# Two-layer decoder with cross-attention, butterfly feed-forward and routed experts

A Trainium2 kernel in Tile, and a series of changes to it. Each change is traced through the code, then its result is given.

The kernel keeps one token tile set `xs[b]` per batch in SBUF and carries it through self-attention, cross-attention and feed-forward phases, then through a second layer and routed experts. Each phase opens its own SBUF pool on the right side, while `work` and `const` stay open throughout; PSUM is divided into the tags `s`, `t` and `o`. In the phase `l0_context_ffn` a loop over `(b, i)` steps mixes the cross-attention of one batch with queued `up` and `down` pieces of earlier batches. TensorE follows program order there through `tc.manual_schedule(engines={PE})`; other instructions are ordered by tracked reads and writes of tiles. A tile takes its slot at its first write and gives it back after its last traced access.

## The kernel

This version passes the check below. Parts that the changes do not touch are left out, as marked.

~~~python
from contextlib import ExitStack, contextmanager
from functools import partial
import numpy as np
import concourse.bass as bass
import concourse.tile as tile
from concourse import mybir
from concourse._compat import with_exitstack
from concourse.masks import make_identity
F32 = mybir.dt.float32
I32 = mybir.dt.int32
AF = mybir.ActivationFunctionType
ALU = mybir.AluOpType
AX = mybir.AxisListType
PSUM = bass.MemoryType.PSUM
P = 128
S = 512
D = 256
S2 = 64
NT = S // P
KC = D // P
NEG = -1.0e30
LN_EPS = 1e-5
PE = mybir.EngineType.PE
SLOT = 2048
TILES = 2
def _pipeline(units, stages, later=None, pieces=1):
    units = list(units)
    stages = [s if isinstance(s, tuple) else (k, s) for k, s in enumerate(stages)]
    for step in range(len(units) + max(k for k, _ in stages)):
        for k, stage in stages:
            if 0 <= step - k < len(units):
                stage(*units[step - k])
        for _ in range(pieces):
            if later:
                later.pop(0)()
    while later:
        later.pop(0)()
@with_exitstack
def decoder_kernel(ctx: ExitStack, tc: tile.TileContext, a: dict, out: bass.AP):
    nc = tc.nc
    NB = a["x"].shape[0]
    NE = a["mo_w1"].shape[0]
    REGION = NB * S
    ETILES = REGION // P
    DOUBLES, SINGLES = 2 * REGION // (TILES * P), NE - 1
    EARLY = 2 * (REGION - S) // (TILES * P) - (NE - 1)
    ROW = D + NE + 1
    pe, act, dve, pool, sp = nc.tensor, nc.scalar, nc.vector, nc.gpsimd, nc.sync
    const = ctx.enter_context(tc.tile_pool(name="const", bufs=1))
    ring = ctx.enter_context(tc.tile_pool(name="ring", bufs=8))
    work = ctx.enter_context(tc.tile_pool(name="work", bufs=2))
    pp = {}
    @contextmanager
    def psum(name, s, t, o):
        pool_of = partial(tc.tile_pool, space=PSUM, reuse_waits="tile")
        with (
            pool_of(name=f"ps_s{name}", bufs=s) as pp["s"],
            pool_of(name=f"ps_t{name}", bufs=t) as pp["t"],
            pool_of(name=f"ps_o{name}", bufs=o) as pp["o"],
        ):
            pp["one"] = o == 1
            yield
    def phase(name):
        return tc.tile_pool(name=name, bufs=2, side="right", reuse_waits="tile")
    def slot(name):
        return ring.tile([P, SLOT], F32, tag="slot", name=name)
    def s_tile(name):
        return pp["s"].tile([P, 2, 512], F32, tag="s", name=name)
    def t_tile(name):
        return pp["t"].tile([P, 4, P], F32, tag="t", name=name)
    def o_tile(name):
        return pp["o"].tile([P, 512], F32, tag="o", name=name)
    def u_tile(name):
        return t_tile(name).rearrange("p i n -> p (i n)") if pp["one"] else o_tile(name)
    n_evac = [0]
    def evac(dst, src):
        n_evac[0] += 1
        if n_evac[0] % 2:
            dve.tensor_copy(dst, src)
        else:
            act.copy(dst, src)
    ident = const.tile([P, P], F32, name="ident")
    make_identity(nc, ident)
    mhalf = const.tile([P, NT], F32, name="mhalf")
    pool.memset(mhalf, -0.5)
    one = const.tile([1, 1], F32, name="one")
    pool.memset(one, 1.0)
    row16 = const.tile([P, 4], F32, name="row16")
# ... lines 89 to 92 left out
    aug = const.tile([P, 1], F32, name="aug")
    dve.tensor_reduce(aug, row16, AX.X, ALU.add)
    noaug = const.tile([P, 1], F32, name="noaug")
    dve.tensor_scalar(noaug, aug, -1.0, 1.0, ALU.mult, ALU.add)
    xs = [const.tile([P, NT, D], F32, name=f"x{b}") for b in range(NB)]
    def load_x(b):
        sp.dma_start(out=xs[b], in_=a["x"][b].rearrange("(i p) d -> p i d", p=P))
    load_x(0)
    def rows(w):
        return w.rearrange("(c p) n -> p c n", p=P)
# ... lines 103 to 112 left out
    wo0 = const.tile([P, KC, D], F32, name="wo0")
# ... lines 114 to 133 left out
    upb = const.tile([P, 8], F32, name="upb")
    sp.dma_start(out=upb, in_=a["ff_upb"].rearrange("(c p) -> p c", p=P))
    dnb = const.tile([P, D], F32, name="dnb")
    dnb2 = work.tile([P, D], F32, tag="r", name="dnb2", bufs=1)
# ... lines 138 to 140 left out
    bo1 = const.tile([P, D], F32, name="bo1")
    sp.dma_start(out=bo1, in_=a["xa_bo"].partition_broadcast(P))
    ctxT = const.tile([P, KC, NB * S2], F32, name="ctxT")
    sp.dma_start(out=ctxT, in_=rows(a["ctxT"]))
    small = const.tile([P, 16], F32, name="small")
    sp.dma_start(out=small, in_=a["small"])
    hmask, rev = small[:, 0:8], small[:, 8:16]
    def transposed(dst, src, width=D):
        for c in range(width // P):
            t = t_tile("tT")
            for i in range(NT):
                pe.transpose(t[:, i, :], src[:, i, c * P : (c + 1) * P], ident)
            evac(dst[:, c, :], t.rearrange("p i n -> p (i n)"))
    def x_transposed(b):
        xT = work.tile([P, KC, S], F32, tag="xT", name="xT")
        transposed(xT, xs[b])
        return xT
    def normed(dst, r, on_act=False, then=None):
        st = work.tile([P, NT, 6], F32, tag="st", name="st")
        mv = work.tile([P, NT, 2], F32, tag="mv", name="mv")
        ve = work.tile([P, NT], F32, tag="ve", name="ve")
        rs = work.tile([P, NT], F32, tag="rs", name="rs")
        for i in range(NT):
            dve.bn_stats(st[:, i, :], r[:, i, :])
            dve.bn_aggr(mv[:, i, :], st[:, i, :])
        dve.tensor_scalar(ve, mv[:, :, 1], LN_EPS, None, ALU.add)
        pool.tensor_tensor(rs, ve, mhalf, ALU.pow)
        def scaling(held=lambda instruction: instruction):
            if on_act:
                dve.scalar_tensor_tensor(ve, mv[:, :, 0], -1.0, rs, ALU.mult, ALU.mult)
            for i in range(NT):
                if on_act:
                    held(
                        act.activation(dst[:, i, :], r[:, i, :], AF.Identity, bias=ve[:, i : i + 1], scale=rs[:, i : i + 1])
                    )
                    continue
                dve.tensor_scalar(
                    dst[:, i, :], r[:, i, :], mv[:, i, 0:1], rs[:, i : i + 1], ALU.subtract, ALU.mult
                )
        if then is None:
            scaling()
        else:
            then.append(scaling)
    def r_tile():
        return work.tile([P, NT, D], F32, tag="r", name="r", bufs=1)
    def project_and_norm(b, lhs, w, n, plus, later=None):
        r = r_tile()
        def piece(i2):
            o = u_tile("o_out").rearrange("p (i n) -> p i n", i=2)
            for j in range(2):
# ... lines 191 to 207 left out
    def p_tile(n=S, bufs=3):
        return ph.tile([P, 2, n], F32, tag="p", name="p", bufs=bufs)
    def pt_tile(bufs=2):
        return ph.tile([P, 2, NT, P], F32, tag="pt", name="pt", bufs=bufs)
    def col(name, n):
        return work.tile([P, n], F32, tag=name, name=name, bufs=4)
    def masked_softmax(s, p, m, n, scale, sums, at):
        nm = col("nm", 2)
        for j in range(2):
# ... lines 217 to 226 left out
        for j in range(2):
# ... lines 228 to 230 left out
            )
    def probs_transposed(p, pt, n):
        for j in range(2):
            t = t_tile("tP")
            for k in range(n):
                pe.transpose(t[:, k, :], p[:, j, k * P : (k + 1) * P], ident)
            evac(pt[j], t[:, 0:n, :])
    def butterfly_ops(bfly, bias_row, ahead=4):
        def in_turn(*operands):
            tc.keep_in_program_order(pool.tensor_tensor(*operands))
        def coef(name, k, at, rows_):
            w = bfly.tile([P, 512], F32, tag="coef", name="coef", bufs=ahead + 1)
            sp.dma_start(out=w[0:rows_], in_=a[name][k, at].partition_broadcast(rows_))
            return w
        def stage(name, k, ys, cross):
# ... lines 246 to 248 left out
            for y, rows_, n in ys:
                v = y.rearrange("p c (k two s) -> p c k two s", two=2, s=stride)
                va, vb = [[v[:, c, :, j, :] for c in range(n)] for j in range(2)]
                def temp(name):
                    t = bfly.tile([P, KC, 512], F32, tag=name, name=name, bufs=1)
                    return [t[0:rows_, c].rearrange("p (k s) -> p k s", s=stride) for c in range(n)]
                def scaled_by(dst, src, w, rows_=rows_):
                    in_turn(dst, src, w[0:rows_].rearrange("p (k s) -> p k s", s=stride), ALU.mult)
# ... lines 257 to 263 left out
        def stages():
            row = bias_row.unsqueeze(1)
            for k in range(10):
                yield from stage("ff_upw", k, ((wup, P, KC), (row, 1, 1)), (1, 2))
            for k in reversed(range(10)):
                yield from stage("ff_dnw", k, ((wdnT, P, KC),), (2, 1))
        waiting, coefs, last = [], 0, None
        for fetch, run, mult in stages():
            waiting.append((fetch and fetch(), run, mult))
            coefs += fetch is not None
            while coefs == ahead:
                w, run, mult = waiting.pop(0)
                if w is not None:
                    last, coefs = w, coefs - 1
                run(*([last] if mult else []))
                yield
        for w, run, mult in waiting:
            last = w if w is not None else last
            run(*([last] if mult else []))
            yield
    live = {}
    def qk_tiles():
        q = ph.tile([P, S], F32, tag="q", name="q")
        k = ph.tile([P, S], F32, tag="k", name="k")
        return q, k
    def l0_prepare(b):
        def turn(c):
            if c == 0:
                live["xT", b] = work.tile([P, KC, S], F32, tag="xT", name="xT")
            t = t_tile("tT")
            for i in range(NT):
                pe.transpose(t[:, i, :], xs[b][:, i, c * P : (c + 1) * P], ident)
            act.copy(live["xT", b][:, c, :], t.rearrange("p i n -> p (i n)"))
        def latent():
            xT = live["xT", b]
            latT = work.tile([P, S], F32, tag="lat", name="lat")
            o = t_tile("o_lat").rearrange("p i n -> p (i n)")
            for k in range(KC):
                pe.matmul(o[0:64, :], lhsT=wlat[:, k, :], rhs=xT[:, k, :], start=(k == 0), stop=(k == KC - 1))
            act.copy(latT[0:64, :], o[0:64, :])
            live["lat", b] = latT
# ... lines 305 to 366 left out
    def l0_shift(b, g):
# ... lines 368 to 377 left out
        for name, x, tab in (("kr", k, rise), ("kf", k, fall), ("qf", q, fall), ("qr", q, rise)):
            t = ph.tile([P, S], F32, tag=name, name=name)
# ... lines 380 to 382 left out
    def l0_probs(b, g, kt):
# ... lines 384 to 388 left out
        if kt > 0:
            for s, h, r in heads:
                pe.matmul(s[:, 0 : kt * P], lhsT=kf[r, keys], rhs=qr[r, 0 : kt * P], start=True, stop=True)
        if kt < NT - 1:
            for s, h, r in heads:
                pe.matmul(s[:, (kt + 1) * P : S], lhsT=kr[r, keys], rhs=qf[r, (kt + 1) * P : S], start=True, stop=True)
        for s, h, r in heads:
            pe.transpose(s[:, keys], diag[:, kt, h, :], ident)
        pts = []
        for s in s2:
            pt = ph.tile([P, 2, S], F32, tag="pt", name="pt", bufs=3)
            tc.keep_in_program_order(act.activation(pt, s, AF.Exp, scale=1.0 / 16.0))
            pts.append(pt)
        live["pt", b, g, kt] = pts
    def l0_values(b, g, kt):
        pts = live.pop(("pt", b, g, kt))
        if kt == 0:
            live["o", b, g] = o_tile("o_pv")
# ... lines 407 to 416 left out
        if kt == NT - 1:
            oT = ph.tile([P, S], F32, tag="oT", name="oT", bufs=1)
            act.copy(oT, live.pop(("o", b, g)))
            live["oT", b, g] = oT
            del live["st", b, g], live["diag", b, g]
    def l0_finish(b, g):
        if g == 0:
            live["att", b] = work.tile([P, NT, D], F32, tag="att", name="att")
        oT, att = live.pop(("oT", b, g)), live["att", b]
        t = t_tile("tO")
        for i in range(NT):
# ... lines 428 to 431 left out
        dve.tensor_tensor(
            att[:, :, g * 64 : (g + 1) * 64].rearrange("p i (h n) -> p i h n", h=4),
            t[:, :, :, 0:16],
            rsum.unsqueeze(3).to_broadcast([P, NT, 4, 16]),
            ALU.mult,
        )
    def l0_output(b):
        made = {}
        def turn(c):
            if c == 0:
                if b == NB - 1:
                    made["aT"] = work.tile([P, KC, S], F32, tag="xT", name="aT")
                else:
                    made["aT"] = ph.tile([P, KC, S], F32, tag="aT", name="aT", bufs=1)
            aT = made["aT"]
            t = t_tile("tT")
            for i in range(NT):
                pe.transpose(t[:, i, :], live["att", b][:, i, c * P : (c + 1) * P], ident)
            act.copy(aT[:, c, :], t.rearrange("p i n -> p (i n)"))
        def product(i2):
            if i2 == 0:
                made["r"] = r_tile()
            aT, r = made["aT"], made["r"]
            o = t_tile("o_out").rearrange("p (j i) n -> p j (i n)", j=2)
            for j in range(2):
                i = 2 * i2 + j
                for c in range(KC):
                    pe.matmul(
                        o[:, j, :], lhsT=aT[:, c, i * P : (i + 1) * P], rhs=wo0[:, c, :], start=(c == 0), stop=(c == KC - 1)
                    )
            dve.tensor_tensor(r[:, 2 * i2 : 2 * i2 + 2, :], o, xs[b][:, 2 * i2 : 2 * i2 + 2, :], ALU.add)
            if i2 == 1:
                normed(xs[b], r, on_act=True, then=None if b == NB - 1 else scalings)
        return [partial(turn, 0), partial(turn, 1), partial(product, 0), partial(product, 1)]
    with tc.tile_pool(name="bfly", bufs=1, side="right") as bfly, phase("l0_self") as ph, psum("a", 3, 1, 1):
        vaug = [ph.tile([P, NT, 288], F32, name=f"vaug{n}", bufs=1) for n in range(2)]
        mneg = ph.tile([P, NT, P], F32, name="mneg", bufs=1)
        pool.memset(mneg, 0.0)
        for n in range(2):
            pool.memset(vaug[n], 1.0)
        scored = slot("scored").rearrange("p (h n) -> p h n", h=4)
        diags = [slot(f"diag{i}").rearrange("p (i h n) -> p i h n", i=NT, h=4) for i in range(2)]
        bias_row = bfly.tile([1, 1024], F32, name="bias_row")
        sp.dma_start(out=bias_row, in_=a["ff_bexp"].rearrange("(o n) -> o n", o=1))
        butterfly = butterfly_ops(bfly, bias_row)
        units = [(b, g) for b in range(NB) for g in range(4)]
        later, scalings = [], []
        with tc.manual_schedule(engines={PE}):
            turn0, turn1, latent, values = l0_prepare(0)
            turn0()
# ... lines 482 to 484 left out
            for c in range(KC):
                for k in range(KC):
# ... lines 487 to 492 left out
                    )
            act.copy(wlat.rearrange("p c n -> p (c n)"), o[:, 0 : KC * 64])
            latent()
            l0_project(*units[0])
            between = [values, partial(l0_project, *units[1])]
            for i in range(NT):
                l0_maxima(*units[0], i)
# ... lines 500 to 505 left out
        for n, (b, g) in enumerate(units):
            maxima = [(*units[n + 2], i) for i in range(NT)] if n + 2 < len(units) else []
            if n == 0:
                maxima = [(*units[1], i) for i in range(2, NT)] + maxima
            if g == 0 and b + 1 < NB:
                later.extend(l0_prepare(b + 1))
            for kt in range(NT):
                l0_probs(b, g, kt)
                if kt:
                    l0_values(b, g, kt - 1)
                elif n:
                    l0_values(*units[n - 1], NT - 1)
                for _ in range(-(-len(maxima) // (NT - kt))):
                    l0_maxima(*maxima.pop(0))
                if kt == 1 and n + 1 < len(units):
# ... lines 521 to 558 left out
    def weights_of_layer_1():
        sp.dma_start(out=wqT, in_=rows(a["at_wqT"]))
        sp.dma_start(out=wkdT, in_=rows(a["at_wkdT"]))
        sp.dma_start(out=wkuT, in_=a["at_wkuT"])
        sp.dma_start(out=wvuT, in_=a["at_wvuT"])
        sp.dma_start(out=cs[:, 0, :], in_=a["rope"][0])
        for h in range(0, P, 32):
            sp.dma_start(out=cs[h : h + 32, 1, :], in_=a["rope"][1][h ^ 32 : (h ^ 32) + 32, :])
        sp.dma_start(out=causal, in_=a["causal"])
    def nothing(*_):
        pass
    def turned_x(b):
        xT = work.tile([P, KC, S], F32, tag="xT", name="xT")
        for c in range(KC):
            t = t_tile("tT")
            for i in range(NT):
                pe.transpose(t[:, i, :], xs[b][:, i, c * P : (c + 1) * P], ident)
            act.copy(xT[:, c, :], t.rearrange("p i n -> p (i n)"))
        return xT
    def l0x_keys(b):
        bd = ph.tile([P, KC, 8, S2], F32, tag="bd", name="bd")
        for c in range(KC):
            pool.tensor_tensor(
                bd[:, c],
                ctxT[:, c, b * S2 : (b + 1) * S2].unsqueeze(1).to_broadcast([P, 8, S2]),
                hmask.unsqueeze(2).to_broadcast([P, 8, S2]),
                ALU.mult,
            )
        mi = ph.tile([P, NT, S2], I32, tag="mi", name="mi")
        sp.dma_start(out=mi, in_=a["mask"][b].rearrange("(i p) k -> p i k", p=P))
        bias = ph.tile([P, NT, S2], F32, tag="bias", name="bias")
        dve.tensor_scalar(bias, mi, 1.0, 4.0e9, ALU.subtract, ALU.mult)
        live["bd", b], live["bias", b] = bd, bias
    def l0x_scores(b, i):
        xT, bd, bias = live["xT", b], live["bd", b], live["bias", b]
        if i == 0:
            live["sums", b] = ph.tile([P, NT, 16], F32, tag="sums", name="sums")
        ss = [s_tile("s_xs") for _ in range(2)]
        for c in range(KC):
            for r in range(4):
                quarter = slice(32 * r, 32 * r + 32)
                pe.matmul(
                    ss[r // 2][:, r % 2, c * P : (c + 1) * P],
                    lhsT=xT[quarter, c, i * P : (i + 1) * P],
                    rhs=bd[quarter, c, 2 * r : 2 * r + 2].rearrange("p h k -> p (h k)"),
                    start=True,
                    stop=True,
                )
        p = ph.tile([P, 16, S2], F32, tag="p", name="p")
        mx = col("mx16", 16)
        for j, s in enumerate(ss):
            dve.tensor_tensor(
                p[:, 8 * j : 8 * j + 8].rearrange("p (r h) k -> p r h k", r=2),
                s[:, :, 0 : 2 * P].rearrange("p r (h k) -> p r h k", k=S2),
                bias[:, i, :].unsqueeze(1).unsqueeze(1).to_broadcast([P, 2, 4, S2]),
                ALU.add,
            )
        dve.tensor_reduce(mx, p, AX.X, ALU.max)
        pool.tensor_tensor(p, p, mx.unsqueeze(2).to_broadcast([P, 16, S2]), ALU.subtract)
        act.activation(p, p, AF.Exp, scale=0.25)
        dve.tensor_reduce(live["sums", b][:, i, :], p, AX.X, ALU.add)
        live["p", b, i] = p
    def l0x_transposes(b, i):
        pf = live.pop(("p", b, i)).rearrange("p h k -> p (h k)")
        if i == 0:
            live["pt", b] = ph.tile([P, 8, S], F32, tag="pt", name="pt", bufs=1)
        pt = live["pt", b]
        for c in range(2):
            t = t_tile("tP")
            for h in range(4):
                pe.transpose(t[:, h, :], pf[:, (4 * c + h) * P : (4 * c + h + 1) * P], ident)
            act.copy(pt[:, 4 * c : 4 * c + 4, i * P : (i + 1) * P], t)
    def l0x_values(b):
        pt = live.pop(("pt", b))
        s = s_tile("s_xpv")
        for c in range(KC):
            for r in range(4):
                pe.matmul(
                    s[32 * r : 32 * r + 32, c, :],
                    lhsT=v2[b % 2][:, 4 * c + r, :],
                    rhs=pt[:, 2 * r + c, :],
                    start=True,
                    stop=True,
                )
        oT = ph.tile([P, KC, S], F32, tag="oT", name="oT", bufs=1)
        for c in range(KC):
            act.copy(oT[:, c, :], s[:, c, :])
        live["oT", b] = oT
        if b + 2 < NB:
            l0x_context(b + 2)
    def l0x_context(b):
        for j in range(2):
            sp.dma_start(
                out=v2[b % 2][64 * j : 64 * (j + 1), :, 16 * j : 16 * (j + 1)],
                in_=a["ctx"][b * S2 : (b + 1) * S2, :].rearrange("k (h two n) -> k h two n", two=2, n=16)[:, :, j, :],
            )
    def l0x_back(b):
        oT, sums = live.pop(("oT", b)), live.pop(("sums", b))
        rsum = ph.tile([P, NT, 16], F32, tag="rsum16", name="rsum16")
        for i in range(NT):
            dve.reciprocal(
                rsum[:, i, :].rearrange("p (c r e) -> p c r e", c=KC, r=4),
                sums[:, i, :].rearrange("p (r c e) -> p c r e", c=KC, r=4),
            )
        rx = ph.tile([P, NT, D], F32, tag="rx", name="rx", bufs=1)
        for i2 in range(2):
            t = t_tile("tO")
            for j in range(2):
                i = 2 * i2 + j
                for c in range(KC):
                    pe.transpose(t[:, 2 * j + c, :], oT[:, c, i * P : (i + 1) * P], ident)
            two = slice(2 * i2, 2 * i2 + 2)
            dve.tensor_tensor(
                rx[:, two, :].rearrange("p i (h n) -> p (i h) n", n=16),
                t.rearrange("p i (h n) -> p (i h) n", n=16),
                rsum[:, two, :].rearrange("p i h -> p (i h)").unsqueeze(2).to_broadcast([P, 32, 16]),
                ALU.mult,
            )
            pool.tensor_tensor(rx[:, two, :], rx[:, two, :], xs[b][:, two, :], ALU.add)
        normed(xs[b], rx, on_act=True)
    ups, downs = [], []
    def ffn(b):
        xT = turned_x(b)
        gs = gates[b % 2]
        made = {}
        def up(f2):
            s = s_tile("s_h")
            for j in range(2):
                f = 2 * f2 + j
                for c in range(KC):
                    pe.matmul(
                        s[:, j, :],
                        lhsT=wup[:, c, f * P : (f + 1) * P],
                        rhs=xT[:, c, :],
                        start=(c == 0),
                        stop=(c == KC - 1),
                    )
            for j in range(2):
                f = 2 * f2 + j
                act.activation(gs[f], s[:, j, :], AF.Gelu, bias=upb[:, f : f + 1])
        def down(i):
            if i == 0:
                xb = work.tile([P, NT, D], F32, tag="att", name="xb")
                pool.tensor_tensor(xb, xs[b], dnb.unsqueeze(1).to_broadcast([P, NT, D]), ALU.add)
                made["xb"], made["r"] = xb, r_tile()
            xb, r = made["xb"], made["r"]
            i2, j = i // 2, i % 2
            if j == 0:
                made["o"] = (t_tile("o_out").rearrange("p i n -> p (i n)") if i2 else o_tile("o_out")).rearrange(
                    "p (i n) -> p i n", i=2
                )
            for f in range(8):
                pe.matmul(
                    made["o"][:, j, :],
                    lhsT=gs[f][:, i * P : (i + 1) * P],
                    rhs=wdn[:, f, :],
                    start=(f == 0),
                    stop=(f == 7),
                )
            if j == 0:
                return
            two = slice(2 * i2, 2 * i2 + 2)
            dve.tensor_tensor(r[:, two, :], made["o"], xb[:, two, :], ALU.add)
            if i2 == 1:
                normed(xs[b], r, on_act=True)
        ups.extend(partial(up, f2) for f2 in range(4))
        waiting.append([partial(down, i) for i in range(NT)])
    waiting = []
    with phase("l0_context_ffn") as ph, tc.manual_schedule(engines={PE}):
        v2 = [ph.tile([P, 8, 32], F32, name=f"v2{n}", bufs=1) for n in range(2)]
        for n in range(2):
            pool.memset(v2[n], 0.0)
            l0x_context(n)
        l0x_keys(0)
        live["xT", 0] = turned_x(0)
        more = [slot(f"gate{n}") for n in range(2)]
        few = ph.tile([P, 8, S], F32, name="few", bufs=1)
        gates = [
            [few[:, f, :] for f in range(8)],
            [more[f // 4][:, f % 4 * S : (f % 4 + 1) * S] for f in range(8)],
        ]
        weights_of_layer_1()
        wdn = ph.tile([P, 8, D], F32, tag="wdn", name="wdn", bufs=1)
        def wdn_piece(f):
            t = t_tile("tW")
            for j in range(4):
                pe.transpose(t[:, j, :], wdnT[:, j % 2, (f + j // 2) * P : (f + j // 2 + 1) * P], ident)
            act.copy(wdn[:, f : f + 2, :].rearrange("p f n -> p (f n)"), t.rearrange("p j n -> p (j n)"))
        steps_ = [(b, i) for b in range(NB) for i in range(NT)]
        early = unfinished + [partial(wdn_piece, f) for f in range(0, 8, 2)]
        def one(queue):
            if queue:
                queue.pop(0)()
            elif early:
                early.pop(0)()
        for n in range(len(steps_) + 3):
            b, i = n // NT, n % NT
            if i == 0 and b + 1 < NB:
                l0x_keys(b + 1)
            if n < len(steps_):
                l0x_scores(b, i)
            if 0 < n <= len(steps_):
                l0x_transposes(*steps_[n - 1])
            one(ups)
            if i == 0 and b:
                l0x_values(b - 1)
            if i == 1 and b:
                l0x_back(b - 1)
            if i == 2 and b + 1 < NB:
                live["xT", b + 1] = turned_x(b + 1)
            if i == 3 and waiting and len(waiting) > 1 or (i == 3 and waiting and not ups):
                downs.extend(waiting.pop(0))
            one(downs)
            if i == 2 and b:
                ffn(b - 1)
        while ups or downs or waiting:
            if ups:
                ups.pop(0)()
            if not downs and waiting and (len(waiting) > 1 or not ups):
                downs.extend(waiting.pop(0))
            if downs:
                downs.pop(0)()
    turned = slot("turned").rearrange("p (two j n) -> p two j n", two=2, j=2)
    woT1 = slot("woT1").rearrange("p (c n) -> p c n", c=8)
    sp.dma_start(out=woT1, in_=rows(a["at_woT"]))
    def big_tile(name, bufs=1):
        return ph.tile([P, 8, S], F32, tag="big", name=name, bufs=bufs)
    dram = ctx.enter_context(tc.tile_pool(name="dram", bufs=1, space=bass.MemoryType.DRAM))
    rows_in = dram.tile([NE * REGION, ROW], F32, name="rows_in")
    total = dram.tile([NB * S + P, D], F32, name="total")
    keep = ctx.enter_context(tc.tile_pool(name="routing", bufs=1))
    inumbers = keep.tile([P, NB * NT + NE], I32, name="inumbers")
    numbers = keep.tile([P, NB * NT + NE], F32, name="numbers")
    tokens_at = keep.tile([P, NB * NT + 1], F32, name="tokens_at")
    pool.iota(inumbers[:, 0 : NB * NT + 1], pattern=[[P, NB * NT + 1]], base=0, channel_multiplier=1)
    dve.tensor_copy(tokens_at, inumbers[:, 0 : NB * NT + 1])
    zero = keep.tile([P, ROW], F32, name="zero")
    pool.memset(zero, 0.0)
    dve.tensor_copy(zero[:, D + NE : D + NE + 1], tokens_at[:, NB * NT : NB * NT + 1])
    fills = rows_in.rearrange("(n r p) d -> n p r d", p=P, r=NT)
    for n in range(NE * REGION // (NT * P)):
        sp.dma_start(out=fills[n], in_=zero.unsqueeze(1).to_broadcast([P, NT, ROW]))
    def l1_prepare(b, c):
        cols = slice(c * P, (c + 1) * P)
        def turn():
            live["xT", b] = x_transposed(b)
        def latent():
            xT = live["xT", b]
            latT = work.tile([P, S], F32, tag="lat", name="lat")
            o = u_tile("o_lat")
            for k in range(KC):
                pe.matmul(o, lhsT=wkdT[:, k, :], rhs=xT[:, k, :], start=(k == 0), stop=(k == KC - 1))
            evac(latT, o)
            live["lat", b] = latT
        def q_and_k():
            xT, latT = live["xT", b], live["lat", b]
            s = s_tile("s_q")
            for kc in range(KC):
                pe.matmul(s[:, 0, :], lhsT=wqT[:, kc, cols], rhs=xT[:, kc, :], start=(kc == 0), stop=(kc == KC - 1))
            pe.matmul(s[:, 1, :], lhsT=wkuT[:, cols], rhs=latT, start=True, stop=True)
            qk = ph.tile([P, 2, S], F32, tag="qk", name="qk", bufs=3)
            other = turned[:, c % 2]
            dve.tensor_tensor(qk, s, cs[:, 0, :].unsqueeze(1).to_broadcast([P, 2, S]), ALU.mult)
            dve.tensor_tensor(other, s, cs[:, 1, :].unsqueeze(1).to_broadcast([P, 2, S]), ALU.mult)
            for h in range(0, P, 32):
                g = h ^ 32
                pool.dma_start(out=qk[h : h + 32], in_=other[g : g + 32], accum_op=ALU.add)
            live["qk", b, c] = qk
        def v():
            latT = live["lat", b]
            t = t_tile("t_v")
            for j in range(NT):
                pe.matmul(t[:, j, :], lhsT=latT[:, j * P : (j + 1) * P], rhs=wvuT[:, cols], start=True, stop=True)
            v = ph.tile([P, NT, P], F32, tag="vc", name="vc", bufs=3)
            act.copy(v, t)
            qk = live.pop(("qk", b, c))
            live["qkv", b, c] = qk[:, 0, :], qk[:, 1, :], v
# ... lines 836 to 838 left out
    GROUPS = ((0, 1), (2,), (3,))
    def scaled(p, sums, n):
        rsum = col("rsum", 4)
        dve.reciprocal(rsum[:, 0:2], sums[:, 0:2])
        for j in range(2):
            dve.tensor_scalar(p[:, j, 0:n], p[:, j, 0:n], rsum[:, j : j + 1], None, ALU.mult)
    put_off = []
    def l1_scores(b, c, m):
# ... lines 847 to 849 left out
        p = ph.tile([P, 2, width], F32, tag=f"p{m}", name="p")
# ... lines 851 to 873 left out
    def l1_blocks(m):
        ats = [sum(j + 1 for j in GROUPS[m] if j < i) for i in GROUPS[m]]
        return [
            [(i, at + k) for i, at in zip(GROUPS[m], ats) if k <= i] for k in range(GROUPS[m][-1] + 1)
        ]
    def l1_transposes(b, c, m):
        p = live.pop(("p", b, c, m))
        pt = pt_tile(bufs=3)
        order = [at for block in l1_blocks(m) for _, at in block]
        for j in range(2):
            t = t_tile("tP")
            for n, at in enumerate(order):
                pe.transpose(t[:, n, :], p[:, j, at * P : (at + 1) * P], ident)
            act.copy(pt[:, j, 0 : len(order), :], t[:, 0 : len(order), :])
        live["pt", b, c, m] = pt
    def out_done(b, c, o, w, n, plus, then=None):
        if c == 0:
            live["aT", b] = big_tile("aT")
        aT = live["aT", b]
        evac(aT[:, c, :], o)
        if c == n - 1:
            project_and_norm(b, aT, w, n, plus(), put_off)
            if then:
                then(b)
# ... lines 898 to 915 left out
    BEHIND = (1, 2, 0)
# ... lines 917 to 958 left out
    HALF = (S + S2) // 2
# ... lines 960 to 972 left out
    def l1x_context_values(b):
        o = u_tile("o_v2")
        for kc in range(KC):
            pe.matmul(o, lhsT=ctxT[:, kc, b * S2 : (b + 2) * S2], rhs=wv2[:, kc, :], start=(kc == 0), stop=(kc == KC - 1))
        vx = [ph.tile([P, S], F32, tag=f"vx{n}", name="vx") for n in range(2)]
        evac(vx[0], o)
        for n in range(2):
            sp.dma_start(out=vx[1][S2 * n : S2 * (n + 1)], in_=vx[0][S2 * (1 - n) : S2 * (2 - n)])
        live["vx", b], live["vx", b + 1] = vx, vx[::-1]
    def l1x_share(b):
        live["xT", b] = x_transposed(b)
    def l1x_project(b, c, what):
        xT = live["xT", b]
        cols = slice(c * P, (c + 1) * P)
        if what == 0:
            q = ph.tile([P, S], F32, tag="q", name="q")
            live["qk", b, c] = q, ph.tile([P, S + 2 * S2], F32, tag="k", name="k")
# ... lines 990 to 1011 left out
        v = ph.tile([P, NT, P], F32, tag="vc", name="vc", bufs=3)
        act.copy(v, t)
        live["qkv", b, c] = *live.pop(("qk", b, c)), v
    def l1x_ahead(b, c, i):
        nb, nc_ = (b, c + 1) if c < 3 else (b + 1, 0)
        if i != 1:
            if nb < NB:
                l1x_project(nb, nc_, {0: 0, 2: 1, 3: 2}[i])
        elif b + 1 < NB:
            if c == 1 and b % 2:
                l1x_context_values(b + 1)
            elif c == 2:
                l1x_share(b + 1)
# ... lines 1025 to 1044 left out
    def l1x_transposes(b, c, i):
        p = live.pop(("p", b, c, i)).rearrange("p j n -> p (j n)")
        if i == 0:
            live["pt", b, c] = pts[c % 2], ph.tile([P, S], F32, tag="pt2", name="pt2")
# ... lines 1049 to 1057 left out
    def l1x_values(b, c, k):
# ... lines 1059 to 1074 left out
        def plus():
            xb = work.tile([P, NT, D], F32, tag="att", name="xb")
            pool.tensor_tensor(xb, xs[b], bo1.unsqueeze(1).to_broadcast([P, NT, D]), ALU.add)
            return xb
        out_done(b, c, o, wo1, 4, plus, routed)
    gb = keep.tile([P, 2, KC], F32, name="gb")
    sp.dma_start(out=gb[:, 0, :], in_=a["mo_gamma"].rearrange("(c p) -> p c", p=P))
    sp.dma_start(out=gb[:, 1, :], in_=a["mo_beta"].rearrange("(c p) -> p c", p=P))
    rw = keep.tile([P, KC, NE], F32, name="rw")
    sp.dma_start(out=rw, in_=rows(a["mo_rwT"]))
    ones = keep.tile([P, P], F32, name="ones")
    under = keep.tile([P, P], F32, name="under")
# ... lines 1087 to 1090 left out
    steps = keep.tile([P, ETILES], F32, name="steps")
    region = keep.tile([P, NE], F32, name="region")
    count = keep.tile([P, NE], F32, name="count")
# ... lines 1094 to 1099 left out
    def e_tile(name):
        return work.tile([P, NT, NE], F32, tag=name, name=name, bufs=1)
    def e_col(name):
        return work.tile([P, NT], F32, tag=name, name=name, bufs=1)
    def over_e(c):
        return c.unsqueeze(2).to_broadcast([P, NT, NE])
    def over_i(c):
        return c.unsqueeze(1).to_broadcast([P, NT, NE])
    def route_norm(b):
        z = keep.tile([P, NT, ROW], F32, tag="zr", name="z")
        normed(z[:, :, 0:D], xs[b])
        dve.tensor_scalar(xs[b], xs[b], 2.0, None, ALU.mult)
        sp.dma_start(out=total[b * S : (b + 1) * S, :].rearrange("(i p) d -> p i d", p=P), in_=xs[b])
        live["z", b] = z
    def route_transposes(b):
        z = live["z", b]
        xnT = work.tile([P, KC, S], F32, tag="xT", name="xnT")
# ... lines 1117 to 1148 left out
    def greatest(pick, left):
        top, hit = e_col("top"), e_tile("hit")
        dve.tensor_reduce(top, left, AX.X, ALU.max)
        dve.tensor_tensor(hit, left, over_e(top), ALU.is_equal)
        dve.tensor_tensor(hit, hit, over_i(rev), ALU.mult)
        dve.tensor_reduce(top, hit, AX.X, ALU.max)
        dve.tensor_tensor(pick, over_i(rev), over_e(top), ALU.is_equal)
        return pick
    def route_picks(b):
# ... lines 1158 to 1162 left out
        picked = work.tile([P, NT + 1, NE], F32, tag="both", name="both", bufs=1)
# ... lines 1164 to 1169 left out
    def route_places(b):
# ... lines 1171 to 1182 left out
        for k in range(2):
            dve.tensor_tensor(hit, picks[k], rank, ALU.mult)
            dve.tensor_reduce(place, hit, AX.X, ALU.add)
            row = work.tile([P, NT], I32, tag=f"irow{k}", name="irow", bufs=2)
# ... lines 1187 to 1194 left out
    tables = ctx.enter_context(tc.tile_pool(name="tables", bufs=1))
    def e_vec(name):
        return tables.tile([P, NE], F32, name=name)
    def passed(dst, c, less, every, op):
        at = steps[:, 0 : ETILES : every]
        n = ETILES // every
        grid = tables.tile([P, NE, ETILES], F32, tag="grid", name="grid")[:, :, 0:n]
        dve.tensor_scalar(dst, c, -float(less), None, ALU.add)
        dve.tensor_tensor(grid, dst.unsqueeze(2).to_broadcast([P, NE, n]), at.unsqueeze(1).to_broadcast([P, NE, n]), op)
        dve.tensor_reduce(dst, grid, AX.X, ALU.add)
    def up_to(dst, n):
        t = tables.tile([P, NE, NE], F32, tag="cum", name="cum")
        dve.tensor_tensor(t, rev.unsqueeze(1).to_broadcast([P, NE, NE]), rev.unsqueeze(2).to_broadcast([P, NE, NE]), ALU.is_ge)
        dve.tensor_tensor(t, t, n.unsqueeze(1).to_broadcast([P, NE, NE]), ALU.mult)
        dve.tensor_reduce(dst, t, AX.X, ALU.add)
    def taken(dst, n, cum, limit):
        dve.tensor_tensor(dst, cum, n, ALU.subtract)
        dve.tensor_scalar(dst, dst, float(limit), None, ALU.min)
        dve.scalar_tensor_tensor(dst, cum, float(limit), dst, ALU.min, ALU.subtract)
    def look_up(e, tile_, mine, n, count_of, cum, first, size):
        spread = [P, n, NE]
        off = tables.tile([P, NE], F32, tag="off", name="off")
# ... lines 1217 to 1221 left out
        past = tables.tile([P, EARLY, NE], F32, tag="past", name="past")[:, 0:n]
# ... lines 1223 to 1231 left out
        none = tables.tile([P, EARLY], F32, tag="none", name="none")[:, 0:n]
        dve.tensor_scalar(none, e, NE - 0.5, float(NE * ETILES - TILES), ALU.is_gt, ALU.mult)
        dve.tensor_tensor(tile_, tile_, none, ALU.max)
    def whole_numbers(tab, name):
        dve.tensor_scalar(tab[:, 0, :], tab[:, 0, :], float(NE - 1), None, ALU.min)
        itab = tables.tile([1, 2, tab.shape[2]], I32, name=name)
        dve.tensor_copy(itab, tab[0:1])
        return itab
    tables_rows = ctx.enter_context(tc.tile_pool(name="rows", bufs=1))
    used = e_vec("used")
    mine1 = tables.tile([P, EARLY, NE], F32, name="mine1")
    LATE = DOUBLES - EARLY
    mine2 = tables.tile([P, LATE + SINGLES + 1, NE], F32, name="mine2")
    where = {}
    def early_blocks():
        full, cum = e_vec("full"), e_vec("cum1")
        passed(full, count, TILES * P, TILES, ALU.is_ge)
        up_to(cum, full)
        tab = tables.tile([P, 2, EARLY], F32, name="tab1")
        look_up(tab[:, 0, :], tab[:, 1, :], mine1, EARLY, full, cum, None, TILES)
        taken(used, full, cum, EARLY)
        itab = whole_numbers(tab, "itab1")
        for n in range(EARLY):
            where[n] = itab[:, :, n], mine1[:, n, :], TILES
    def late_blocks():
        tiles, pairs, cum, more = e_vec("tiles"), e_vec("pairs"), e_vec("cum2"), e_vec("more")
        n = LATE + SINGLES + 1
        tab = tables.tile([P, 2, n], F32, name="tab2")
# ... lines 1260 to 1281 left out
    def moe_load(n, into):
        at, _, size = where[n]
        cells = tables.tile([1, 2], I32, tag="cells", name="cells", bufs=8)
# ... lines 1285 to 1289 left out
        xr = into.tile([P, TILES, ROW], F32, tag="xr", name="xr")[:, 0:size]
# ... lines 1291 to 1294 left out
    def moe_pre(n):
        size = where[n][2]
        xr = live["load", n][0]
        xnT = ph.tile([P, KC, TILES * P], F32, tag="xnT", name="xnT")[:, :, 0 : size * P]
# ... lines 1299 to 1310 left out
    def moe_up(n):
# ... lines 1312 to 1314 left out
        h = ph.tile([P, 8, TILES * P], F32, tag="h", name="h").rearrange("p f n -> p (f n)")[:, 0 : 8 * size * P]
# ... lines 1316 to 1331 left out
    def moe_down(n):
# ... lines 1333 to 1345 left out
        wt = ph.tile([P, TILES, NE], F32, tag="wt", name="wt", bufs=2)[:, 0:size]
        share = ph.tile([P, TILES], F32, tag="share", name="share", bufs=2)[:, 0:size]
        to = ph.tile([P, TILES], I32, tag="to", name="to", bufs=4)[:, 0:size]
# ... lines 1349 to 1353 left out
        y = ph.tile([P, TILES, D], F32, tag="y", name="y", bufs=3)
# ... lines 1355 to 1365 left out
    AHEAD = 1
    def routed(b):
        pieces = [partial(f, b) for f in (route_norm, route_transposes, route_odds, route_picks, route_places)]
        if b == NB - 1:
            last_route.extend(pieces[:1] + 2 * [nothing] + pieces[1:])
            return
        product = put_off.pop()
        put_off.extend([lambda: (product(), pieces[0]()), nothing] + pieces[1:])
        if b == NB - 2:
            put_off.append(early_blocks)
            put_off.extend(partial(moe_load, n, tables_rows) for n in range(AHEAD))
# ... lines 1377 to 1388 left out
    xrows = ctx.enter_context(tc.tile_pool(name="xrows", bufs=5, side="right"))
# ... lines 1390 to 1397 left out
    for b in range(NB):
        y = ph.tile([P, NT, D], F32, tag="y_out", name="y_out", bufs=4)
        normed(y, halves[b], on_act=True)
        act.dma_start(out=out[b].rearrange("(p i) d -> p i d", p=P), in_=y)
def _shape_constants():
# ... lines 1403 to 1410 left out
    rope = np.stack([np.tile(cos.T, (2, 1)), np.tile(sin.T, (2, 1))])
# ... lines 1412 to 1418 left out
def _padded_heads(w):
    w = w.reshape(w.shape[0], -1, 16)
    return np.pad(w, ((0, 0), (0, 0), (0, 16))).reshape(w.shape[0], -1)
# ... lines 1422 to 1424 left out
    def maps(w):
        return w.transpose(0, 2, 3, 1).reshape(10, 4, 512)
# ... lines 1427 to 1466 left out
def kernel(**inputs):
# ... lines 1468 to 1471 left out
    for name, v in _arrays(inputs).items():
        arrays[f"in_{name}"] = v
        args[name] = nc.dram_tensor(f"in_{name}", v.shape, mybir.dt.from_np(v.dtype), kind="ExternalInput").ap()
    out = nc.dram_tensor("out_0", arrays["in_x"].shape, F32, kind="ExternalOutput").ap()
# ... lines 1476 to 1480 left out
~~~

## The check

Each version is built for the chip and then run in the instruction-level simulator with its race detector on. The run must end, and the outputs must be finite and agree with the reference within bounds. A version can fail by a data race (a PSUM bank conflict among them), a semaphore race, a deadlock, NaN or inf, wrong values, a read of memory that it has not written, or a refusal by the build. The simulator fills memory that was never written with NaN and refuses most reads of bytes that still belong to an earlier tile. Tile gives a tile its slot at its first write; tiles of one tag take their slots in the order in which the code first writes them, while other ready work may be reordered; a deadlock over slots is found when the kernel is built.

## Change 1, to the kernel above

~~~diff
--- before.py
+++ after.py
@@ -674,13 +674,15 @@
                 rsum[:, two, :].rearrange("p i h -> p (i h)").unsqueeze(2).to_broadcast([P, 32, 16]),
                 ALU.mult,
             )
-            pool.tensor_tensor(rx[:, two, :], rx[:, two, :], xs[b][:, two, :], ALU.add)
-        normed(xs[b], rx, on_act=True)
-    ups, downs = [], []
+            dve.tensor_tensor(rx[:, two, :], rx[:, two, :], xs[b][:, two, :], ALU.add)
+        normed(xs[b], rx, on_act=True, then=backs)
+    ups, downs, backs, ends = [], [], [], []
     def ffn(b):
         xT = turned_x(b)
         gs = gates[b % 2]
         made = {}
+        xb = work.tile([P, NT, D], F32, tag="att", name="xb")
+        pool.tensor_tensor(xb, xs[b], dnb.unsqueeze(1).to_broadcast([P, NT, D]), ALU.add)
         def up(f2):
             s = s_tile("s_h")
             for j in range(2):
@@ -696,18 +698,17 @@
             for j in range(2):
                 f = 2 * f2 + j
                 act.activation(gs[f], s[:, j, :], AF.Gelu, bias=upb[:, f : f + 1])
-        def down(i):
-            if i == 0:
-                xb = work.tile([P, NT, D], F32, tag="att", name="xb")
-                pool.tensor_tensor(xb, xs[b], dnb.unsqueeze(1).to_broadcast([P, NT, D]), ALU.add)
-                made["xb"], made["r"] = xb, r_tile()
-            xb, r = made["xb"], made["r"]
+        def down(n):
+            if n == 0:
+                made["r"] = r_tile()
+            r = made["r"]
+            i, half = n // 2, n % 2
             i2, j = i // 2, i % 2
-            if j == 0:
+            if j == 0 and half == 0:
                 made["o"] = (t_tile("o_out").rearrange("p i n -> p (i n)") if i2 else o_tile("o_out")).rearrange(
                     "p (i n) -> p i n", i=2
                 )
-            for f in range(8):
+            for f in range(4 * half, 4 * half + 4):
                 pe.matmul(
                     made["o"][:, j, :],
                     lhsT=gs[f][:, i * P : (i + 1) * P],
@@ -715,14 +716,14 @@
                     start=(f == 0),
                     stop=(f == 7),
                 )
-            if j == 0:
+            if j == 0 or half == 0:
                 return
             two = slice(2 * i2, 2 * i2 + 2)
             dve.tensor_tensor(r[:, two, :], made["o"], xb[:, two, :], ALU.add)
             if i2 == 1:
-                normed(xs[b], r, on_act=True)
+                normed(xs[b], r, on_act=True, then=ends)
         ups.extend(partial(up, f2) for f2 in range(4))
-        waiting.append([partial(down, i) for i in range(NT)])
+        waiting.append([partial(down, n) for n in range(2 * NT)])
     waiting = []
     with phase("l0_context_ffn") as ph, tc.manual_schedule(engines={PE}):
         v2 = [ph.tile([P, 8, 32], F32, name=f"v2{n}", bufs=1) for n in range(2)]
@@ -751,24 +752,32 @@
                 queue.pop(0)()
             elif early:
                 early.pop(0)()
+        def scale(queue):
+            if queue:
+                queue.pop(0)(tc.keep_in_program_order)
         for n in range(len(steps_) + 3):
             b, i = n // NT, n % NT
-            if i == 0 and b + 1 < NB:
-                l0x_keys(b + 1)
             if n < len(steps_):
                 l0x_scores(b, i)
+            if i == 3 and waiting and (len(waiting) > 1 or not ups):
+                downs.extend(waiting.pop(0))
+            one(downs)
+            one(ups)
+            scale(ends)
             if 0 < n <= len(steps_):
                 l0x_transposes(*steps_[n - 1])
-            one(ups)
             if i == 0 and b:
                 l0x_values(b - 1)
             if i == 1 and b:
                 l0x_back(b - 1)
+            if i == 2 and b:
+                scale(backs)
             if i == 2 and b + 1 < NB:
                 live["xT", b + 1] = turned_x(b + 1)
-            if i == 3 and waiting and len(waiting) > 1 or (i == 3 and waiting and not ups):
-                downs.extend(waiting.pop(0))
-            one(downs)
+            if i == 0 and b + 1 < NB:
+                l0x_keys(b + 1)
+            if downs:
+                downs.pop(0)()
             if i == 2 and b:
                 ffn(b - 1)
         while ups or downs or waiting:
@@ -776,8 +785,11 @@
                 ups.pop(0)()
             if not downs and waiting and (len(waiting) > 1 or not ups):
                 downs.extend(waiting.pop(0))
-            if downs:
-                downs.pop(0)()
+            for _ in range(2):
+                if downs:
+                    downs.pop(0)()
+                scale(ends)
+        scale(ends)
     turned = slot("turned").rearrange("p (two j n) -> p two j n", two=2, j=2)
     woT1 = slot("woT1").rearrange("p (c n) -> p c n", c=8)
     sp.dma_start(out=woT1, in_=rows(a["at_woT"]))
~~~

The change defers the scalings of l0x_back and ffn into backs and ends, computes xb at ffn's call, halves the down pieces and reorders the loop. Two things are to be checked: whether an o_out tile held over several half pieces leaves ps_t slots for the transposes between them, and whether every deferred scaling runs before xs[b] is read and the r slot is rewritten.

The `i2 == 1` o_out is a `t_tile`, first written by piece `n = 4` (step `i == 1`) and read by `n = 7` (step `i == 2`). Between them PE fills two tP and two tO, then two tP and two tT. The passing kernel fills tP and tT between its pieces 2 and 3 on the same in-order PE, so ps_t has at least two slots. Each of these tiles is emptied by `act.copy` or `dve.tensor_tensor`, neither needing later PE work, so the slot beside o_out keeps turning. Only `half == 1` with `j == 1` reads o_out, after `stop=(f == 7)`.

`scale(backs)` at `i == 2` precedes `ffn(b - 1)`, which reads `xs[b - 1]`. Piece 7 fills `ends` at `i == 2`; `scale(ends)` runs at `i == 3`, and the next batch first writes r at its piece 3, one step later. In the drain loop `scale(ends)` follows each piece, so an entry left by the main loop runs after piece 0 and the last batch's runs after its piece 7. Every scaling therefore precedes layer 1's reads of `xs`. The earlier xb fits the two att slots: piece 7 of batch k, its last reader, stands just before `ffn(k + 2)` in the same step.

Verdict: it passes the check.

Result: the version passed the check.

## Change 2, on top of change 1

~~~diff
--- before.py
+++ after.py
@@ -21,6 +21,7 @@
 NEG = -1.0e30
 LN_EPS = 1e-5
 PE = mybir.EngineType.PE
+ALL = {PE, mybir.EngineType.Activation, mybir.EngineType.DVE, mybir.EngineType.Pool}
 SLOT = 2048
 TILES = 2
 def _pipeline(units, stages, later=None, pieces=1):
@@ -615,9 +616,11 @@
             )
         dve.tensor_reduce(mx, p, AX.X, ALU.max)
         pool.tensor_tensor(p, p, mx.unsqueeze(2).to_broadcast([P, 16, S2]), ALU.subtract)
-        act.activation(p, p, AF.Exp, scale=0.25)
-        dve.tensor_reduce(live["sums", b][:, i, :], p, AX.X, ALU.add)
         live["p", b, i] = p
+    def l0x_exps(b, i):
+        act.activation(live["p", b, i], live["p", b, i], AF.Exp, scale=0.25)
+    def l0x_sums(b, i):
+        dve.tensor_reduce(live["sums", b][:, i, :], live["p", b, i], AX.X, ALU.add)
     def l0x_transposes(b, i):
         pf = live.pop(("p", b, i)).rearrange("p h k -> p (h k)")
         if i == 0:
@@ -674,7 +677,7 @@
                 rsum[:, two, :].rearrange("p i h -> p (i h)").unsqueeze(2).to_broadcast([P, 32, 16]),
                 ALU.mult,
             )
-            dve.tensor_tensor(rx[:, two, :], rx[:, two, :], xs[b][:, two, :], ALU.add)
+            pool.tensor_tensor(rx[:, two, :], rx[:, two, :], xs[b][:, two, :], ALU.add)
         normed(xs[b], rx, on_act=True, then=backs)
     ups, downs, backs, ends = [], [], [], []
     def ffn(b):
@@ -721,9 +724,9 @@
             two = slice(2 * i2, 2 * i2 + 2)
             dve.tensor_tensor(r[:, two, :], made["o"], xb[:, two, :], ALU.add)
             if i2 == 1:
-                normed(xs[b], r, on_act=True, then=ends)
+                normed(xs[b], r, on_act=True)
         ups.extend(partial(up, f2) for f2 in range(4))
-        waiting.append([partial(down, n) for n in range(2 * NT)])
+        waiting.append([partial(down, i) for i in range(NT)])
     waiting = []
     with phase("l0_context_ffn") as ph, tc.manual_schedule(engines={PE}):
         v2 = [ph.tile([P, 8, 32], F32, name=f"v2{n}", bufs=1) for n in range(2)]
@@ -754,31 +757,39 @@
                 early.pop(0)()
         def scale(queue):
             if queue:
-                queue.pop(0)(tc.keep_in_program_order)
+                queue.pop(0)()
         for n in range(len(steps_) + 3):
             b, i = n // NT, n % NT
+            first = n == NT
             if n < len(steps_):
                 l0x_scores(b, i)
+            if 0 < n <= len(steps_):
+                l0x_sums(*steps_[n - 1])
             if i == 3 and waiting and (len(waiting) > 1 or not ups):
                 downs.extend(waiting.pop(0))
             one(downs)
-            one(ups)
-            scale(ends)
             if 0 < n <= len(steps_):
                 l0x_transposes(*steps_[n - 1])
+            if i == 1 and b > 1:
+                l0x_back(b - 1)
+            one(ups)
+            if i == 2 and b > 1 or n == NT + 1:
+                scale(backs)
+            if i == 3:
+                scale(ends)
+            if n < len(steps_):
+                l0x_exps(b, i)
             if i == 0 and b:
                 l0x_values(b - 1)
-            if i == 1 and b:
-                l0x_back(b - 1)
-            if i == 2 and b:
-                scale(backs)
+            if first:
+                l0x_back(0)
             if i == 2 and b + 1 < NB:
                 live["xT", b + 1] = turned_x(b + 1)
+            if downs:
+                downs.pop(0)()
             if i == 0 and b + 1 < NB:
                 l0x_keys(b + 1)
-            if downs:
-                downs.pop(0)()
-            if i == 2 and b:
+            if i == 2 and b > 1 or n == NT + 1:
                 ffn(b - 1)
         while ups or downs or waiting:
             if ups:
@@ -788,7 +799,7 @@
             for _ in range(2):
                 if downs:
                     downs.pop(0)()
-                scale(ends)
+            scale(ends)
         scale(ends)
     turned = slot("turned").rearrange("p (two j n) -> p two j n", two=2, j=2)
     woT1 = slot("woT1").rearrange("p (c n) -> p c n", c=8)
~~~

The change splits the exponentials and sums out of l0x_scores, moves l0x_back, the scalings and ffn within the loop, and queues NT down pieces per batch, normed without deferral. Two things are to be checked: whether each p is exponentiated before l0x_sums and l0x_transposes read it, and whether the queued values of n make down cover every row tile, both halves and the final normed.

`l0x_scores` leaves the shifted logits in `live["p", b, i]`, and `l0x_exps(b, i)` is traced later in the same step. `l0x_sums(*steps_[n - 1])` and `l0x_transposes(*steps_[n - 1])` belong to the following step, so both are traced as readers of the exponential's write and wait for it. The p tag has two slots, and the p of two steps earlier has had its last reader before a new one is written. This place holds.

`down(n)` decodes its argument by `i, half = n // 2, n % 2`, so a batch needs n from 0 to 7. The new queue, `[partial(down, i) for i in range(NT)]`, passes only 0 to 3. These give i = 0, 0, 1, 1, and `i2 = i // 2` is 0 each time. Row tiles 2 and 3 are never multiplied, `r[:, 2:4, :]` is never written, and `if i2 == 1:` never lets `normed(xs[b], r, on_act=True)` run.

That call is the only write of the feed-forward result into `xs[b]`. Every batch enters layer 1 with the cross-attention result from `backs`: finite numbers, but the feed-forward block is missing.

Verdict: it gives wrong values.

Result: the version gave wrong values.

~~~text
output 0 (8, 512, 256): relative error 3.320e-01 (under 2e-2 is asked for); farthest at (5, 151, 171): -2.1517906188964844 for 1.2743021249771118
~~~

## Change 3, on top of change 1

~~~diff
--- before.py
+++ after.py
@@ -785,11 +785,8 @@
                 ups.pop(0)()
             if not downs and waiting and (len(waiting) > 1 or not ups):
                 downs.extend(waiting.pop(0))
-            for _ in range(2):
-                if downs:
-                    downs.pop(0)()
-                scale(ends)
-        scale(ends)
+            if downs:
+                downs.pop(0)()
     turned = slot("turned").rearrange("p (two j n) -> p two j n", two=2, j=2)
     woT1 = slot("woT1").rearrange("p (c n) -> p c n", c=8)
     sp.dma_start(out=woT1, in_=rows(a["at_woT"]))
~~~

The change makes the loop that drains ups, downs and waiting pop one down piece per pass, and removes the scale(ends) calls in and after it. Two things are to be checked: whether every scaling that normed appends to ends is run before later code reads xs[b], and whether the single r slot is free of pending readers when the next batch's down writes it.

`ffn(k)` runs at step 4(k + 1) + 2. Its eight pieces enter `downs` at the next block's `i == 3`, when two batches wait, and leave two per step, so piece 7 runs at step 4(k + 3) + 2. For k = NB − 3 that is 4·NB + 2, the last step of the loop. There `scale(ends)` stands before the second `downs.pop(0)()`, so the scaling that piece 7's `normed(xs[b], r, on_act=True, then=ends)` appends is still in `ends` when the loop exits. Batches NB − 2 and NB − 1 are drained wholly by the `while` loop, which adds two more entries. No line from there on pops `ends`, so three scalings are never issued.

For r, a slot is given back after its last traced access. The missing scalings are no traced readers, so after the `bn_stats` reads the next batch's write takes the slot, and nothing blocks.

A scaling is what writes `dst[:, i, :]`, here `xs[b]`. For the last three batches `xs[b]` keeps the cross-attention result, and `x_transposed(b)` in layer 1 reads it. Their outputs are finite and wrong.

Verdict: it gives wrong values.

Result: the version gave wrong values.

~~~text
output 0 (8, 512, 256): relative error 1.842e-01 (under 2e-2 is asked for); farthest at (5, 151, 171): -2.1517906188964844 for 1.2743021249771118
~~~

## Change 4, on top of change 1

~~~diff
--- before.py
+++ after.py
@@ -21,6 +21,7 @@
 NEG = -1.0e30
 LN_EPS = 1e-5
 PE = mybir.EngineType.PE
+ALL = {PE, mybir.EngineType.Activation, mybir.EngineType.DVE, mybir.EngineType.Pool}
 SLOT = 2048
 TILES = 2
 def _pipeline(units, stages, later=None, pieces=1):
@@ -461,7 +462,7 @@
                     )
             dve.tensor_tensor(r[:, 2 * i2 : 2 * i2 + 2, :], o, xs[b][:, 2 * i2 : 2 * i2 + 2, :], ALU.add)
             if i2 == 1:
-                normed(xs[b], r, on_act=True, then=None if b == NB - 1 else scalings)
+                normed(xs[b], r, on_act=True, then=ends if b == NB - 1 else scalings)
         return [partial(turn, 0), partial(turn, 1), partial(product, 0), partial(product, 1)]
     with tc.tile_pool(name="bfly", bufs=1, side="right") as bfly, phase("l0_self") as ph, psum("a", 3, 1, 1):
         vaug = [ph.tile([P, NT, 288], F32, name=f"vaug{n}", bufs=1) for n in range(2)]
@@ -615,9 +616,11 @@
             )
         dve.tensor_reduce(mx, p, AX.X, ALU.max)
         pool.tensor_tensor(p, p, mx.unsqueeze(2).to_broadcast([P, 16, S2]), ALU.subtract)
-        act.activation(p, p, AF.Exp, scale=0.25)
-        dve.tensor_reduce(live["sums", b][:, i, :], p, AX.X, ALU.add)
         live["p", b, i] = p
+    def l0x_exps(b, i):
+        act.activation(live["p", b, i], live["p", b, i], AF.Exp, scale=0.25)
+    def l0x_sums(b, i):
+        dve.tensor_reduce(live["sums", b][:, i, :], live["p", b, i], AX.X, ALU.add)
     def l0x_transposes(b, i):
         pf = live.pop(("p", b, i)).rearrange("p h k -> p (h k)")
         if i == 0:
@@ -674,15 +677,18 @@
                 rsum[:, two, :].rearrange("p i h -> p (i h)").unsqueeze(2).to_broadcast([P, 32, 16]),
                 ALU.mult,
             )
-            dve.tensor_tensor(rx[:, two, :], rx[:, two, :], xs[b][:, two, :], ALU.add)
+            (pool if b else dve).tensor_tensor(rx[:, two, :], rx[:, two, :], xs[b][:, two, :], ALU.add)
         normed(xs[b], rx, on_act=True, then=backs)
-    ups, downs, backs, ends = [], [], [], []
+    ups, downs, backs, ends, pluses = [], [], [], [], []
     def ffn(b):
         xT = turned_x(b)
         gs = gates[b % 2]
         made = {}
-        xb = work.tile([P, NT, D], F32, tag="att", name="xb")
-        pool.tensor_tensor(xb, xs[b], dnb.unsqueeze(1).to_broadcast([P, NT, D]), ALU.add)
+        def more():
+            xb = work.tile([P, NT, D], F32, tag="att", name="xb")
+            pool.tensor_tensor(xb, xs[b], dnb.unsqueeze(1).to_broadcast([P, NT, D]), ALU.add)
+            made["xb"] = xb
+        pluses.append(more)
         def up(f2):
             s = s_tile("s_h")
             for j in range(2):
@@ -701,14 +707,14 @@
         def down(n):
             if n == 0:
                 made["r"] = r_tile()
-            r = made["r"]
+            xb, r = made["xb"], made["r"]
             i, half = n // 2, n % 2
             i2, j = i // 2, i % 2
             if j == 0 and half == 0:
                 made["o"] = (t_tile("o_out").rearrange("p i n -> p (i n)") if i2 else o_tile("o_out")).rearrange(
                     "p (i n) -> p i n", i=2
                 )
-            for f in range(4 * half, 4 * half + 4):
+            for f in range(8):
                 pe.matmul(
                     made["o"][:, j, :],
                     lhsT=gs[f][:, i * P : (i + 1) * P],
@@ -716,7 +722,7 @@
                     start=(f == 0),
                     stop=(f == 7),
                 )
-            if j == 0 or half == 0:
+            if j == 0:
                 return
             two = slice(2 * i2, 2 * i2 + 2)
             dve.tensor_tensor(r[:, two, :], made["o"], xb[:, two, :], ALU.add)
@@ -725,7 +731,7 @@
         ups.extend(partial(up, f2) for f2 in range(4))
         waiting.append([partial(down, n) for n in range(2 * NT)])
     waiting = []
-    with phase("l0_context_ffn") as ph, tc.manual_schedule(engines={PE}):
+    with phase("l0_context_ffn") as ph, tc.manual_schedule(engines=ALL):
         v2 = [ph.tile([P, 8, 32], F32, name=f"v2{n}", bufs=1) for n in range(2)]
         for n in range(2):
             pool.memset(v2[n], 0.0)
@@ -754,33 +760,45 @@
                 early.pop(0)()
         def scale(queue):
             if queue:
-                queue.pop(0)(tc.keep_in_program_order)
+                queue.pop(0)()
         for n in range(len(steps_) + 3):
             b, i = n // NT, n % NT
+            first = n == NT
             if n < len(steps_):
                 l0x_scores(b, i)
+            if 0 < n <= len(steps_):
+                l0x_sums(*steps_[n - 1])
             if i == 3 and waiting and (len(waiting) > 1 or not ups):
                 downs.extend(waiting.pop(0))
             one(downs)
-            one(ups)
-            scale(ends)
             if 0 < n <= len(steps_):
                 l0x_transposes(*steps_[n - 1])
+            if i == 1 and b > 1:
+                l0x_back(b - 1)
+            one(ups)
+            if i == 2 and b > 1 or n == NT + 1:
+                scale(backs)
+            if i == 3:
+                scale(ends)
+            if n < len(steps_):
+                l0x_exps(b, i)
             if i == 0 and b:
                 l0x_values(b - 1)
-            if i == 1 and b:
-                l0x_back(b - 1)
-            if i == 2 and b:
-                scale(backs)
+            if first:
+                l0x_back(0)
             if i == 2 and b + 1 < NB:
                 live["xT", b + 1] = turned_x(b + 1)
+            if downs:
+                downs.pop(0)()
             if i == 0 and b + 1 < NB:
                 l0x_keys(b + 1)
-            if downs:
-                downs.pop(0)()
-            if i == 2 and b:
+            if i == 3 and pluses:
+                pluses.pop(0)()
+            if i == 2 and b > 1 or n == NT + 1:
                 ffn(b - 1)
         while ups or downs or waiting:
+            if pluses:
+                pluses.pop(0)()
             if ups:
                 ups.pop(0)()
             if not downs and waiting and (len(waiting) > 1 or not ups):
@@ -788,7 +806,7 @@
             for _ in range(2):
                 if downs:
                     downs.pop(0)()
-                scale(ends)
+            scale(ends)
         scale(ends)
     turned = slot("turned").rearrange("p (two j n) -> p two j n", two=2, j=2)
     woT1 = slot("woT1").rearrange("p (c n) -> p c n", c=8)
~~~

The change puts four engines in program order, splits out exponentials and sums, moves xb into pluses, defers the last l0_output scaling into ends, and runs all eight f in each down piece. Two things are to be checked: whether the eight pieces per batch leave the right r and normed calls, and whether every scaling in ends precedes the next write of the r slot and reads of xs.

Each piece now runs `for f in range(8)` with its own start and stop, so n = 2i and n = 2i + 1 compute the same columns twice; r receives the same sums again. The return is only `if j == 0:`, however, so pieces 6 and 7, both i = 3, each reach `normed(xs[b], r, on_act=True, then=ends)`. One batch appends two scalings, both reading its r.

Batch 0's pieces start at step 11, two per step, so 6 and 7 run at step 14. In the step loop `scale(ends)` now runs only at `i == 3` and pops one entry: step 15 can issue just one of the two. At step 16 piece 2 of batch 1 (i = 1, j = 1) is the first write of the next r, by `dve.tensor_tensor(r[:, two, :], ...)`. The r tag has `bufs=1`, and batch 0's r stays held until its remaining scaling has read it.

That scaling is issued at step 19 or later, and its activations need `ve` from `dve.scalar_tensor_tensor`. VectorE is in program order, so this instruction stands behind the blocked write: the write waits for the slot, the slot for the scaling, the scaling for the write. The build deadlocks.

Verdict: it deadlocks.

Result: the version deadlocked.

~~~text
DeadlockException: Deadlock detected!
Tile both_20650 (needed by I-20651, InstMemset from kernel.py::1194) is waiting for a slot of tag 'both' (without tag= or offset=, a tile's tag is its name) of pool 'work' (bufs=1); all of that tag's slots are held by both_19821.
Tile mi_8728 (needed by I-8729, InstDMACopy from kernel.py::589) is waiting for a slot of tag 'mi' (without tag= or offset=, a tile's tag is its name) of pool 'l0_context_ffn' (bufs=2); all of that tag's slots are held by mi_8044, mi_8386.
Tile r_7926 (needed by I-7997, InstTensorTensor from kernel.py::728) is waiting for a slot of tag 'r' (without tag= or offset=, a tile's tag is its name) of pool 'work' (bufs=1); all of that tag's slots are held by r_7589.
If the tiles on a line above must be live at the same time, raise bufs= for their tag or give some of them another tag.
[cut]
~~~

## Change 5, on top of change 1

~~~diff
--- before.py
+++ after.py
@@ -21,6 +21,7 @@
 NEG = -1.0e30
 LN_EPS = 1e-5
 PE = mybir.EngineType.PE
+ALL = {PE, mybir.EngineType.Activation, mybir.EngineType.DVE, mybir.EngineType.Pool}
 SLOT = 2048
 TILES = 2
 def _pipeline(units, stages, later=None, pieces=1):
@@ -615,9 +616,11 @@
             )
         dve.tensor_reduce(mx, p, AX.X, ALU.max)
         pool.tensor_tensor(p, p, mx.unsqueeze(2).to_broadcast([P, 16, S2]), ALU.subtract)
-        act.activation(p, p, AF.Exp, scale=0.25)
-        dve.tensor_reduce(live["sums", b][:, i, :], p, AX.X, ALU.add)
         live["p", b, i] = p
+    def l0x_exps(b, i):
+        act.activation(live["p", b, i], live["p", b, i], AF.Exp, scale=0.25)
+    def l0x_sums(b, i):
+        dve.tensor_reduce(live["sums", b][:, i, :], live["p", b, i], AX.X, ALU.add)
     def l0x_transposes(b, i):
         pf = live.pop(("p", b, i)).rearrange("p h k -> p (h k)")
         if i == 0:
@@ -627,7 +630,8 @@
             t = t_tile("tP")
             for h in range(4):
                 pe.transpose(t[:, h, :], pf[:, (4 * c + h) * P : (4 * c + h + 1) * P], ident)
-            act.copy(pt[:, 4 * c : 4 * c + 4, i * P : (i + 1) * P], t)
+            copies.append(partial(act.copy, pt[:, 4 * c : 4 * c + 4, i * P : (i + 1) * P], t))
+    copies = []
     def l0x_values(b):
         pt = live.pop(("pt", b))
         s = s_tile("s_xpv")
@@ -674,7 +678,7 @@
                 rsum[:, two, :].rearrange("p i h -> p (i h)").unsqueeze(2).to_broadcast([P, 32, 16]),
                 ALU.mult,
             )
-            dve.tensor_tensor(rx[:, two, :], rx[:, two, :], xs[b][:, two, :], ALU.add)
+            pool.tensor_tensor(rx[:, two, :], rx[:, two, :], xs[b][:, two, :], ALU.add)
         normed(xs[b], rx, on_act=True, then=backs)
     ups, downs, backs, ends = [], [], [], []
     def ffn(b):
@@ -725,7 +729,7 @@
         ups.extend(partial(up, f2) for f2 in range(4))
         waiting.append([partial(down, n) for n in range(2 * NT)])
     waiting = []
-    with phase("l0_context_ffn") as ph, tc.manual_schedule(engines={PE}):
+    with phase("l0_context_ffn") as ph, tc.manual_schedule(engines=ALL):
         v2 = [ph.tile([P, 8, 32], F32, name=f"v2{n}", bufs=1) for n in range(2)]
         for n in range(2):
             pool.memset(v2[n], 0.0)
@@ -754,31 +758,44 @@
                 early.pop(0)()
         def scale(queue):
             if queue:
-                queue.pop(0)(tc.keep_in_program_order)
+                queue.pop(0)()
         for n in range(len(steps_) + 3):
             b, i = n // NT, n % NT
+            first = n == NT
             if n < len(steps_):
                 l0x_scores(b, i)
+            if 0 < n <= len(steps_):
+                l0x_sums(*steps_[n - 1])
             if i == 3 and waiting and (len(waiting) > 1 or not ups):
                 downs.extend(waiting.pop(0))
             one(downs)
-            one(ups)
-            scale(ends)
             if 0 < n <= len(steps_):
                 l0x_transposes(*steps_[n - 1])
+            if n <= NT:
+                while copies:
+                    copies.pop(0)()
+            if i == 1 and b > 1:
+                l0x_back(b - 1)
+            one(ups)
+            while copies:
+                copies.pop(0)()
+            if i == 2 and b > 1 or n == NT + 1:
+                scale(backs)
+            if i == 3:
+                scale(ends)
+            if n < len(steps_):
+                l0x_exps(b, i)
             if i == 0 and b:
                 l0x_values(b - 1)
-            if i == 1 and b:
-                l0x_back(b - 1)
-            if i == 2 and b:
-                scale(backs)
+            if first:
+                l0x_back(0)
             if i == 2 and b + 1 < NB:
                 live["xT", b + 1] = turned_x(b + 1)
+            if downs:
+                downs.pop(0)()
             if i == 0 and b + 1 < NB:
                 l0x_keys(b + 1)
-            if downs:
-                downs.pop(0)()
-            if i == 2 and b:
+            if i == 2 and b > 1 or n == NT + 1:
                 ffn(b - 1)
         while ups or downs or waiting:
             if ups:
@@ -788,7 +805,7 @@
             for _ in range(2):
                 if downs:
                     downs.pop(0)()
-                scale(ends)
+            scale(ends)
         scale(ends)
     turned = slot("turned").rearrange("p (two j n) -> p two j n", two=2, j=2)
     woT1 = slot("woT1").rearrange("p (c n) -> p c n", c=8)
~~~

The change puts four engines in program order, splits the exponentials and sums out of l0x_scores, and queues the copies of l0x_transposes in copies, to be issued later in the step. Two things are to be checked: whether ps_t has a slot for every t_tile first written while copies are still queued, and whether each xb finds a free att slot at its place in Pool's order.

An s tile is 2 × 512 × 4 B, two of PSUM's eight 2 KiB banks (the Trainium skill, "PSUM — Partial Sum Buffer"). `l0x_scores` fills its two s tiles alternately, so at least four banks go to `s`; `o_tile` needs one, leaving ps_t at most three slots. Batch 0's pieces start at step 11, two per step. At step 13 `one(downs)` runs piece 4, which opens o_out in ps_t until piece 7. `l0x_transposes` then fills two tP, and with `n <= NT` false their copies stay queued. All three slots are held when `l0x_back(2)` writes tO.

A tP slot returns only through its `act.copy`, issued after `one(ups)`. `ffn(1)`, called at step 10, still has an `up` queued, so its Gelu stands before the copies on the in-order ScalarE. That Gelu needs `up` matmuls, which stand behind tO's transposes on the in-order PE. So tO waits for the copies, the copies for Gelu, Gelu for the matmuls, and the matmuls for tO: a deadlock.

The att tag has two slots; the third xb, of `ffn(2)`, comes at step 14 after piece 7's read, beyond the jam.

Verdict: it deadlocks.

Result: the version deadlocked.

~~~text
DeadlockException: Deadlock detected!
Tile both_20236 (needed by I-20237, InstMemset from kernel.py::1193) is waiting for a slot of tag 'both' (without tag= or offset=, a tile's tag is its name) of pool 'work' (bufs=1); all of that tag's slots are held by both_19407.
Tile mi_8567 (needed by I-8568, InstDMACopy from kernel.py::589) is waiting for a slot of tag 'mi' (without tag= or offset=, a tile's tag is its name) of pool 'l0_context_ffn' (bufs=2); all of that tag's slots are held by mi_7979, mi_8273.
Tile tO_7728 (needed by I-7729, InstMatmult from kernel.py::673) is waiting for a slot of tag 't' of pool 'ps_tb' (bufs=3); all of that tag's slots are held by o_out_7706, tP_7712, tP_7717.
If the tiles on a line above must be live at the same time, raise bufs= for their tag or give some of them another tag.
[cut]
~~~
